# A change to a kernel

A Trainium2 kernel in raw Bass. Each change is traced through the code before it is run; then its result is given, and at the end why.

## The inputs

From the reference program:

~~~python
kernel_name = 'mk_seq_preln_d2_jaxref_r8_7530a3'
~~~

The reference program's inputs, by name, type and shape:

~~~text
L0_attn_h: float32 [4, 1024, 128]
L0_attn_Wqvk: float32 [128, 384]
L0_attn_Wo: float32 [128, 128]
L0_ffn_router_w: float32 [128, 8]
L0_ffn_gate_proj: float32 [8, 128, 352]
L0_ffn_up_proj: float32 [8, 128, 352]
L0_ffn_down_proj: float32 [8, 352, 128]
L1_attn_w_q: float32 [128, 128]
L1_attn_w_k: float32 [128, 32]
L1_attn_w_v: float32 [128, 32]
L1_attn_w_o: float32 [128, 128]
L1_attn_g: float32 [128]
L1_ffn_W1: float32 [128, 512]
L1_ffn_b1: float32 [512]
L1_ffn_quantum_phases: float32 [512]
L1_ffn_quantum_weights_real: float32 [512]
L1_ffn_quantum_weights_imag: float32 [512]
L1_ffn_W2: float32 [512, 128]
L1_ffn_b2: float32 [128]
~~~

## The kernel

This version passes the check below. Parts that the changes do not touch are left out, as marked.

~~~python
from contextlib import ExitStack
import numpy as np
import concourse.bass as bass
from concourse import mybir
F32 = mybir.dt.float32
I32 = mybir.dt.int32
BF16 = mybir.dt.bfloat16
ALU = mybir.AluOpType
ACT = mybir.ActivationFunctionType
AX = mybir.AxisListType.X
P = 128
B, S, D = 4, 1024, 128
H, HD, KV = 16, 8, 4
T = B * S // P
GT = 4
NG = T // GT
GW = GT * P
E, F0 = 8, 352
FCH = [(0, 128), (128, 128), (256, 96)]
F0P = 384
NGRP = 2
GU = NG // NGRP
TILES = (2 * GU * GW + E * (P - 1)) // P
CAP = GU * GW
# ... lines 25 to 31 stand in the diff
RMS_EPS = float(np.finfo(np.float32).eps)
SCALE = 1.0 / float(np.sqrt(D))
MASKED = -1e30
NQ = B * 4
# ... lines 36 to 39 left out
PR = 8
HALF = 512
TWO_PI = 2.0 * np.pi
# ... lines 43 to 47 left out
AT_ONE = 1
class Chain:
    def __init__(self, eng, sem, own_wait=False):
        self.eng, self.sem, self.start, self.n, self.own_wait = eng, sem, 0, 0, own_wait
    def done(self, ins):
        self.n += 1
        ins.then_inc(self.sem, 1)
        self.eng.wait_ge(self.sem, self.start + self.n)
        if self.own_wait:
            self.eng.nop(nofuse=True)
class Heads:
# ... lines 59 to 72 left out
    def order(self, letters):
        out, count, borrowed = [], dict.fromkeys("abpmsctn", 0), []
        for at, letter in enumerate(letters):
# ... lines 76 to 91 left out
            else:
                kind = {"n": "ON", "s": "MC"}[letter]
# ... lines 94 to 101 left out
EARLY = {
    "tensor": [{}, {1: (0, 0), 3: (0, 1), 6: (0, 2), 7: (1, 0), 9: (1, 1)}],
# ... lines 104 to 147 stand in the diff
          W1, b1, phases, w_real, w_imag, W2, b2, rope, out):
    q_parts = [nc.dram_tensor(f"q_parts{l}", (SPL, P, B * S), BF16, kind="Internal").ap() for l in range(2)]
    k_parts = [nc.dram_tensor(f"k_parts{l}", (SPL, r, B * S), BF16, kind="Internal").ap()
               for l, r in enumerate((P, KV * HD))]
    dispatch = [nc.dram_tensor(f"dispatch{g}", ((E + 1) * CAP, ROW), F32, kind="Internal").ap() for g in range(NGRP)]
# ... lines 153 to 155 left out
    with ExitStack() as ctx:
        def sb(name, shape, dt=F32):
            return ctx.enter_context(nc.sbuf_tensor(name, shape, dt))
        def sem(name):
            return ctx.enter_context(nc.semaphore(name))
# ... lines 161 to 163 left out
        Q = sb("Q", [P, SLOTS, 4, S], BF16)
        K = sb("K", [P, SLOTS, 4, S], BF16)
        V = sb("V", [P, SLOTS, 8, 4 * (HD + 1)])
        probs = sb("probs", [P, PR, HALF])
# ... lines 168 to 173 left out
        spare = Q[:, :, :, :].rearrange("p s j n -> p (s j n)").bitcast(F32)
        hT_all = spare[:, 0:B * S]
        def part(at, *dims):
            n = int(np.prod(dims))
            flat = spare[:, at:at + n]
            if len(dims) == 3:
# ... lines 180 to 189 stand in the diff
        hid, arg, turns = (spare_k[:, n * FC * GW:(n + 1) * FC * GW].rearrange("p (c n) -> p c n", c=FC)
                           for n in range(3))
# ... lines 192 to 239 left out
        exped = sb("exped", [P, 2, GT, E])
        rank = sb("rank", [P, GU, GT, E])
# ... lines 242 to 248 left out
        mv_r = sb("mv_r", [P, NG, GT, 2])
# ... lines 250 to 254 left out
        index = sb("index", [P, GU, 2, GT], I32)
# ... lines 256 to 258 left out
        t_expert = sb("t_expert", [P, TILES])
# ... lines 260 to 263 left out
        expert_of = sb("expert_of", [P, NGRP, TILES], I32)
        skip = sb("skip", [P, NGRP, TILES], I32)
        meta = sb("meta", [P, TS, 2])
        target = sb("target", [P, TS], I32)
        lower = sb("lower", [P, E, E])
        rc = sb("rc", [P, GT, E])
        r1 = sb("r1", [P, GT])
        r2 = sb("r2", [P, GT])
# ... lines 272 to 282 left out
        ps = ctx.enter_context(nc.psum_tensor("ps", [P, 8, 512], F32))
# ... lines 284 to 288 left out
        x_in = [sem(f"x_in{b}") for b in range(B)]
        wqvk_in, w_in = sem("wqvk_in"), sem("w_in")
        consts, k_ones = sem("consts"), sem("k_ones")
        rstd_first = sem("rstd_first")
        vec, pool_own = sem("vector_own"), sem("gpsimd_own")
# ... lines 294 to 299 left out
        s = [{n: sem(f"{n}{l}") for n in names} for l in range(2)]
        for l in range(2):
            s[l]["parts_written"] = [sem(f"parts_written{l}_{half}") for half in range(2)]
        loaded = [[sem(f"loaded{l}_{k}") for k in range(SLOTS)] for l in range(2)]
        pre = {n: sem("pre_" + n) for n in
               ("turned", "copied", "small", "small_read", "stats", "rstd", "normed", "exped", "picked", "indexed",
                "tables")}
        scattered = [sem(f"scattered{v}") for v in range(GU)]
# ... lines 308 to 314 stand in the diff
              ("attn_staged", "a_turned", "a_ready", "wo_out", "added", "stats", "rstd", "normed", "turned", "h_ready",
               "hidden", "arg", "hid", "turns", "reduced", "sine", "mixed", "relu", "y_out", "y_ready", "stored")}
        theta = {n: sem("theta_" + n) for n in ("reduced", "sines")}
# ... lines 318 to 334 left out
        def _(sp):
            for b in range(B):
                tiles = slice(b * BT, (b + 1) * BT)
                sp.dma_start(x[:, tiles, :], x_dram[:, tiles, :]).then_inc(x_in[b], 16)
            for semaphore in starting:
                sp.sem_inc(semaphore, 1)
            sp.sem_inc(ff["y_out"], FC)
            def load_tile(g, t):
                n = TILES * g + t
                k = n % TS
                if t == 0:
                    sp.wait_ge(pre["tables"], g + 1)
                    for v in range(GU):
                        sp.wait_ge(scattered[v], 16 * 2 * GT * (g + 1))
                if n >= TS:
                    sp.wait_ge(ex["turned"], n - TS + 1)
                    sp.wait_ge(ex["y_ready"], n - TS + 1)
                    sp.wait_ge(ex["target"], n - TS + 1)
                row = sp.value_load(row_of[0:1, g, t:t + 1], min_val=0, max_val=(E + 1) * CAP - P)
                expert = sp.value_load(expert_of[0:1, g, t:t + 1], min_val=0, max_val=E - 1)
                sp.dma_start(x_tile[:, k, :], dispatch[g][bass.ds(row, P), 0:D]).then_inc(tile_in[k], 16)
                sp.dma_start(meta[:, k, :], dispatch[g][bass.ds(row, P), bass.ds(expert * 2 + D, 2)])\
                    .then_inc(tile_in[k], 16)
            def load_back(u):
# ... lines 359 to 366 stand in the diff
                sp.dma_start(y_in[:, par, :, :, :], tokens_of[:, u * GT:(u + 1) * GT, :, :]).then_inc(y_loaded[par], 16)
            for l in range(2):
                sl = s[l]
                def load(b, q):
                    for a in range(SPL):
                        heads = q_parts[l][a, :, bass.ts(b, S)].rearrange("(h i) n -> i h n", i=HD)
                        heads = heads[:, 4 * q:4 * q + 4, :] if l == 0 else heads[:, q:H:KV, :]
                        for r in range(SPL):
                            row = (a * SPL + r) * HD
                            sp.dma_start(Q[row:row + HD, q, :, :], heads).then_inc(loaded[l][q], 16)
                            keys = k_parts[l][r, :, bass.ts(b, S)].rearrange("(h i) n -> i h n", i=HD)
                            keys = keys[:, 4 * q:4 * q + 4, :] if l == 0 else keys[:, q:q + 1, :]
                            sp.dma_start(K[row:row + HD, q, 0:keys.shape[1], :], keys).then_inc(loaded[l][q], 16)
                    w = (HD + 1) * (4 if l == 0 else 1)
                    sp.dma_start(V[:, q, :, 0:w], v1[:, bass.ts(b, 8), w * q:w * q + w]).then_inc(loaded[l][q], 16)
                def negmax_rows(q, g):
                    sp.wait_ge(sl["negmaxT_ready"], g + 1)
                    sp.dma_start(Q[CROSS:KROWS, q, :, :].rearrange("c j (i n) -> c (j i) n", n=P),
                                 negmaxT[:, :]).then_inc(sl["negmax_rows"], 16)
                sp.wait_ge(k_ones, 2)
                sp.wait_ge(sl["v_taken"], 2 + AT_ONE)
                for half in range(2):
                    sp.wait_ge(sl["parts_written"][half], 32)
                for q in range(2):
                    load(0, q)
                sp.wait_ge(sl["v_taken"], NG + AT_ONE)
# ... lines 393 to 420 left out
        def _(pool):
# ... lines 422 to 450 left out
            def inverse(ready, done, u, tmp=rtmp[:, :], var=mv[:, :, 1], to=rstd[:, :]):
                pool.wait_ge(ready, u + 1)
# ... lines 453 to 479 stand in the diff
                for b in range(B):
                    pool.wait_ge(s[0]["stats_ready"], b + 1)
# ... lines 482 to 486 left out
            def inverse_rms(u):
                pool.wait_ge(s[1]["stats_ready"], u + 1)
                apart(pool)
                var = mv1[:, :, 1]
                own.done(pool.tensor_scalar(rtmp1[:, :], var, LN_EPS, 1.0, ALU.add, ALU.mult))
                own.done(pool.tensor_tensor(rms[:, :], rtmp1[:, :], power[:, :], ALU.pow))
                own.done(pool.tensor_tensor(rtmp1[:, :], var, rms[:, :], ALU.mult))
                own.done(pool.tensor_tensor(rtmp1[:, :], rtmp1[:, :], rms[:, :], ALU.mult))
                own.done(pool.tensor_scalar(rtmp1[:, :], rtmp1[:, :], RMS_EPS, 1.0, ALU.add, ALU.mult))
                own.done(pool.tensor_tensor(rtmp1[:, :], rtmp1[:, :], power[:, :], ALU.pow))
                own.done(pool.tensor_tensor(rstd_all[:, bass.ts(u, GT)], rms[:, :], rtmp1[:, :], ALU.mult))
                pool.sem_inc(s[1]["rstd_ready"], 1)
            def write_parts(l):
                sl = s[l]
                rows_k = P if l == 0 else KV * HD
# ... lines 502 to 507 stand in the diff
                        pool.dma_start(k_parts[l][:, :, bass.ts(u, GW)].rearrange("c p n -> p c n"),
                                       parts[0:rows_k, half, 1, :, :]).then_inc(sl["parts_written"][half], 16)
# ... lines 510 to 515 left out
            for n in range(NGRP * (E + 1) * CAP // (FILL * P)):
                g, c = n % NGRP, n // NGRP
                pool.wait_ge(s[0]["attn_done"], n + 1 + AT_ONE)
                place_of = dispatch[g][c * FILL * P:(c + 1) * FILL * P, :].rearrange("(p r) w -> p (r w)", p=P)
                pool.dma_start(place_of, some).then_inc(filled, 16)
            pool.wait_ge(filled, 16 * NGRP * (E + 1) * CAP // (FILL * P))
            for step in range(LAST):
                route(0, step)
            pool.wait_ge(s[0]["attn_done"], 2 * NQ + AT_ONE)
# ... lines 525 to 527 left out
            for g in range(NGRP):
                for t in range(TILES):
                    if g == 0:
                        route(1, t)
                    elif t in TAKE:
                        inverse_rms(TAKE.index(t))
                    if g or t >= 2:
# ... lines 535 to 542 stand in the diff
                apart(pool)
                own.done(pool.tensor_scalar(turns[:, c, :], arg[:, c, :], 1.0, ROUND, ALU.mult, ALU.add))
                pool.tensor_scalar(turns[:, c, :], turns[:, c, :], -ROUND, 1.0,
                                   ALU.add, ALU.mult).then_inc(ff["turns"], 1)
            def add_b2(u):
                pool.wait_ge(ff["stored"], 16 * u + AT_ONE)
# ... lines 549 to 568 left out
        def _(pe):
            def turn(src, bank, done):
                for k in range(GT):
                    last = pe.transpose(ps[:, bank, k * P:(k + 1) * P], src[:, k, :], ident[:, :])
                last.then_inc(done, 1)
            def project(l):
# ... lines 575 to 581 left out
                def turned(u, half):
# ... lines 583 to 609 left out
            def attention(l):
                sl, hd = s[l], LAYERS[l]
                G, nB = hd.G, 4 * hd.G
                rows = HD + 1
# ... lines 614 to 692 left out
                def batch(b, final):
                    for q in range(4):
# ... lines 695 to 697 left out
                        for ev in hd.events:
# ... lines 699 to 714 left out
                            elif ev[0] == "PV":
                                pv(g, q, ev[1])
                                if final and q == 3 and l == 0:
                                    pe.wait_ge(sl["max_done"], 32 * NQ)
                                    route(0, ev[1])
                                elif final and q == 3 and ev[1] in EARLY["tensor"][l]:
                                    pe.wait_ge(sl["max_done"], 32 * NQ)
                                    ff_prepare(*EARLY["tensor"][l][ev[1]], early=True)
                            elif ev[0] == "MT" and more_1:
                                free(ev[2], g)
                                pe.wait_ge(sl["attn_done"], 2 * g + ev[3] + AT_ONE)
                                negmax_turn(g + 1, turn_bank(ev[2]))
                            elif ev[0] == "OT":
                                free(ev[2], g)
                                pe.wait_ge(sl["attn_done"], 2 * g + ev[1] + AT_ONE)
                                pe.wait_ge(sl["negmaxT_ready"], g + 1 + (ev[3] if more_1 else 0))
                                out_turn(g, ev[1], turn_bank(ev[2]))
                pe.wait_ge(sl["rest_done"] if l == 0 else sl["qk_sb"], 2 * NG + AT_ONE)
                pe.wait_ge(sl["v_taken"], NG + AT_ONE)
# ... lines 734 to 736 left out
                pe.wait_ge(sl["attn_done"], 2 * NQ + AT_ONE)
            def route(g, step):
# ... lines 739 to 760 stand in the diff
                    elif kind == "PF":
                        v = u % GU
                        pe.wait_ge(pre["picked"], u + 1)
# ... lines 764 to 769 left out
                    last.then_inc(pre["small"], 1)
            def turn_tile(n):
                k = n % TS
                pe.wait_ge(tile_in[k], 32 * (n // TS + 1))
                if n >= 1:
                    pe.wait_ge(ex["h_ready"], n)
# ... lines 776 to 793 stand in the diff
                    pe.wait_ge(ex["mul"], n - 1)
                pe.matmul(ps[:, 2 + par, 0:F0], hT_tile[:, par, :],
                          wu[:, bass.ds(expert, 1), :].rearrange("p a f -> p (a f)"),
                          start=True, stop=True).then_inc(ex["up"], 1)
            def turn_acts(n):
                pe.wait_ge(ex["mul"], n + 1)
                if n >= 1:
                    pe.wait_ge(ex["act_ready"], n)
# ... lines 802 to 810 stand in the diff
                    pe.wait_ge(ex["y_ready"], n)
                for c, (f, w) in enumerate(FCH):
                    last = pe.matmul(ps[:, 5, P:2 * P], actsT[0:w, n % 2, c, :],
                                     wd[0:w, c, bass.ds(expert, 1), :].rearrange("p a d -> p (a d)"),
                                     start=(c == 0), stop=(c == len(FCH) - 1))
# ... lines 816 to 837 stand in the diff
                    pe.wait_ge(ff["attn_staged"], u + 1)
# ... lines 839 to 859 left out
            def ff_out(u, c):
                pe.wait_ge(ff["relu"], FC * u + c + 1)
                if c == 0:
                    pe.wait_ge(ff["y_ready"], u + AT_ONE)
# ... lines 864 to 905 left out
        def _(act):
# ... lines 907 to 911 left out
            def project(l):
                sl = s[l]
                nh = H if l == 0 else KV
                rows = (P, P if l == 0 else KV * HD)
# ... lines 916 to 925 left out
                def body(v, half, more):
# ... lines 927 to 929 left out
                    for n in range(2):
# ... lines 931 to 934 left out
                        else:
                            act.wait_ge(sl["qk_sb"], 2 * u + n + 1 + AT_ONE)
                            src = qk32[0:r, n, :]
                        act.activation(parts[0:r, half, n, 0, :], src, ACT.Copy).then_inc(sl["hi_done"], 1)
                    act.wait_ge(sl["v_out"], u + 1)
                    act.activation(v1[:, bass.ts(u, GT), 0:nh * (HD + 1)]
                                   .rearrange("p t (h i) -> p t h i", i=HD + 1)[:, :, :, 0:HD],
                                   ps[:, 4 * half + 3, 0:GT * nh * HD].rearrange("p (t h i) -> p t h i", t=GT, i=HD),
                                   ACT.Copy).then_inc(sl["v_taken"], 1)
                    for n in range(2):
                        r = rows[n]
                        act.wait_ge(sl["rest_done"], 2 * u + n + 1 + AT_ONE)
                        act.activation(parts[0:r, half, n, 1, :], rest[0:r, n, :], ACT.Copy)\
                            .then_inc(sl["mid_done"], 1)
                    if more:
# ... lines 950 to 955 stand in the diff
                    for half in range(2):
# ... lines 957 to 959 left out
            def attention(l):
                sl, hd = s[l], LAYERS[l]
                G, nB = hd.G, 4 * hd.G
                def negmax_copy(g, bank):
# ... lines 964 to 966 left out
                    act.activation(negmaxT[:, :], ps[0:SPL * 32, bank, 0:P // 2].bitcast(BF16),
                                   ACT.Copy).then_inc(sl["negmaxT_ready"], 1)
                negmax_copy(0, turn_bank(1))
                def batch(b, final):
                    for q in range(4):
                        g = 4 * b + q
                        for ev in hd.events:
                            if ev[0] == "B":
# ... lines 975 to 980 left out
                                act.activation(probs[:, (4 * m + j) % PR, c:HALF], ps[:, B_BANKS[(4 * m + j) % 3], c:HALF],
                                               ACT.Exp, scale=SCALE).then_inc(sl["exp_done"], 1)
# ... lines 983 to 995 left out
            def route(g, step):
# ... lines 997 to 1011 stand in the diff
                act.wait_ge(ex["turned"], n + 1)
# ... lines 1013 to 1016 left out
            def gate_tile(n):
                act.wait_ge(ex["gate"], n + 1)
                if n >= 2:
# ... lines 1020 to 1031 stand in the diff
                for n in range(NGRP * TILES):
                    if n >= 3:
# ... lines 1034 to 1045 left out
            def ff_prepare(u, stage, early=False):
                first, third = (1, 1) if early else (0, 7)
                if stage == 0:
                    act.wait_ge(ff["a_turned"], u + 1 + AT_ONE)
                    act.activation(aT[:, :], ps[:, first, :], ACT.Copy).then_inc(ff["a_ready"], 1)
                else:
                    act.wait_ge(ff["turned"], u + 1)
                    act.activation(hT_all[:, bass.ts(u, GW)], ps[:, third, :], ACT.Copy).then_inc(ff["h_ready"], 1)
# ... lines 1054 to 1061 left out
            def hidden(u, c):
# ... lines 1063 to 1065 left out
                act.activation(arg[:, c, :], ps[:, 2 + c, :], ACT.Identity, bias=argb[:, c:c + 1],
                               scale=0.1 / TWO_PI).then_inc(ff["arg"], 1)
# ... lines 1068 to 1099 left out
        def _(dve):
# ... lines 1101 to 1139 left out
            def project(l):
                sl = s[l]
                rows = (P, P if l == 0 else KV * HD)
# ... lines 1143 to 1164 left out
                def body(u, half, more):
                    src = [ps[0:rows[n], 4 * half + 1 + n, :] for n in range(2)]
                    if l == 1:
                        for n, out_sem in enumerate(("q_out", "k_out")):
                            dve.wait_ge(sl[out_sem], u + 1)
                            dve.wait_ge(sl["rest_done"], 2 * u + AT_ONE)
                            dve.tensor_tensor(qk32[0:rows[n], n, :], src[n], ropeT[0:rows[n], half * GW:(half + 1) * GW],
                                              ALU.mult).then_inc(sl["qk_sb"], 1)
# ... lines 1173 to 1175 left out
                    dve.wait_ge(sl["split_done"], 2 * u + AT_ONE)
# ... lines 1177 to 1180 left out
                    for n in range(2):
                        dve.wait_ge(sl["mid_done"], 2 * u + n + 1)
                        dve.tensor_tensor(parts[0:rows[n], half, n, 2, :], rest[0:rows[n], n, :],
                                          parts[0:rows[n], half, n, 1, :], ALU.subtract).then_inc(sl["split_done"], 1)
# ... lines 1185 to 1188 left out
                norm(1)
                if l == 0:
# ... lines 1191 to 1196 stand in the diff
            def attention(l):
                sl, hd = s[l], LAYERS[l]
                def row_max(quad, j, i, par):
# ... lines 1200 to 1214 left out
                def normalise_out(g, b, q, h, bank):
                    dve.wait_ge(sl["o_turned"], 2 * g + h + 1 + AT_ONE)
# ... lines 1217 to 1228 left out
                def batch(b, final):
                    for q in range(4):
                        g = 4 * b + q
                        more_1, more_2 = not (final and q == 3), not (final and q >= 2)
                        for ev in hd.events:
# ... lines 1234 to 1243 left out
                            elif ev[0] == "PV" and final and q == 3 and ev[1] in EARLY["vector"][l]:
                                dve.wait_ge(sl["attn_done"], 2 * 4 + AT_ONE)
# ... lines 1246 to 1251 left out
            def over_e(a):
                return a.unsqueeze(2).broadcast_to([P, GT, E])
# ... lines 1254 to 1256 left out
            def add_out(u, n, second):
                dve.wait_ge(pre["small"], n + 1)
                xs = x[:, u * GT:(u + 1) * GT, :]
                tell(dve.tensor_tensor(xs, xs, ps[:, second, :].rearrange("p (t d) -> p t d", t=GT), ALU.add),
                     pre["small_read"], n + 1)
                statistics(u, pre["stats"], mv_r[:, u, :, :])
            def norm_rows(u):
# ... lines 1264 to 1272 stand in the diff
                dve.wait_ge(pre["small"], n + 1)
                lg = ps[:, second, 0:GT * E].rearrange("p (t e) -> p t e", t=GT)
                own.done(dve.tensor_reduce(r1[:, :], lg, AX, ALU.max))
                if u >= 2:
# ... lines 1277 to 1286 stand in the diff
                mine = rc[:, :, :].unsqueeze(3).broadcast_to([P, GT, E, E])
                other = rc[:, :, :].unsqueeze(2).broadcast_to([P, GT, E, E])
                dve.tensor_tensor(cmp1[:, :, :, :], other, mine, ALU.is_gt)
# ... lines 1290 to 1304 stand in the diff
                    own.done(dve.tensor_copy(count[:, v, 0, :], count[:, v - 1, GT, :]))
                for k in range(GT):
                    last = dve.tensor_tensor(count[:, v, k + 1, :], count[:, v, k, :], picked[:, v, k, :], ALU.add)
                    if k + 1 < GT:
                        own.done(last)
                tell(last, pre["picked"], u + 1)
# ... lines 1311 to 1316 stand in the diff
                for choice in range(2):
                    own.done(dve.scalar_tensor_tensor(chosen[:, choice, :, :], rank[:, v, :, :], float(choice),
# ... lines 1319 to 1329 stand in the diff
                own.done(dve.tensor_scalar(tiles_of[:, :], tiles_of[:, :], ROUND, None, ALU.add))
                own.done(dve.tensor_scalar(tiles_of[:, :], tiles_of[:, :], ROUND, None, ALU.subtract))
                own.done(dve.tensor_tensor(pick_e[:, 0:E, :], upto[:, :, :],
                                           tiles_of[:, :].unsqueeze(1).broadcast_to([P, E, E]), ALU.mult))
# ... lines 1334 to 1340 stand in the diff
                own.done(dve.tensor_scalar(t_first[:, :], t_first[:, :], float(P), None, ALU.mult))
                dve.scalar_tensor_tensor(row_of[:, g, :], t_expert[:, :], float(CAP), t_first[:, :], ALU.mult, ALU.add)
                own.done(dve.tensor_tensor(pick_e[:, :, :], over_t(e_iota[:, :]), over_tile(t_expert[:, :]), ALU.is_equal))
                own.done(dve.tensor_tensor(pick_e[:, :, :], pick_e[:, :, :], over_t(total[:, :]), ALU.mult))
                own.done(dve.tensor_reduce(t_count[:, :], pick_e[:, :, :], AX, ALU.add))
                own.done(dve.scalar_tensor_tensor(t_row[:, :], t_first[:, :], p_iota[:, 0:1], t_count[:, :],
                                                  ALU.add, ALU.is_ge))
                dve.tensor_scalar(skip[:, g, :], t_row[:, :], SKIP, None, ALU.mult).then_inc(pre["tables"], 1)
# ... lines 1349 to 1367 stand in the diff
                dve.wait_ge(ex["up"], n + 1)
                if n >= 2:
# ... lines 1370 to 1377 left out
                    .then_inc(ex["act_ready"], 1)
            def aim(n):
# ... lines 1380 to 1386 stand in the diff
                par = u % 2
                xs = x[:, u * GT:(u + 1) * GT, :]
                dve.wait_ge(y_loaded[par], 16 * (u // 2 + 1))
                own.done(dve.tensor_tensor(xs, xs, y_in[:, par, :, 0, :], ALU.add))
                tell(dve.tensor_tensor(xs, xs, y_in[:, par, :, 1, :], ALU.add), y_taken, u + 1)
                statistics_rms(u)
            def experts():
                for n in range(NGRP * TILES):
# ... lines 1395 to 1404 left out
                        phases_terms()
                    if t == SINES + 6:
# ... lines 1407 to 1414 stand in the diff
                for k in range(GT):
                    last = dve.bn_stats(stats[:, k, :], x[:, u * GT + k, :])
# ... lines 1417 to 1421 left out
                dve.tensor_copy(mv_all[:, bass.ts(u, GT), :], mv1[:, :, :]).then_inc(s[1]["stats_ready"], 1)
            def ff_prepare(u, stage, early=False):
                second = 3 if early else 1
                if stage == 0:
                    dve.wait_ge(ff["a_turned"], u + AT_ONE)
                    dve.tensor_copy(tokens[:, :, :], attn[:, bass.ts(u, GT), :]).then_inc(ff["attn_staged"], 1)
# ... lines 1428 to 1432 left out
                else:
                    dve.wait_ge(ff["stats"], u + 1)
                    if not isinstance(u, int) or u > 0:
                        dve.wait_ge(ff["turned"], u)
# ... lines 1437 to 1492 left out
def kernel(**inputs):
# ... lines 1494 to 1497 left out
    for name, a in [(n, inputs[n]) for n in _INS] + [("rope", rope_table())]:
# ... lines 1499 to 1501 left out
        args.append(nc.dram_tensor(f"in_{name}_dram", a.shape, mybir.dt.from_np(a.dtype), kind="ExternalInput").ap())
# ... lines 1503 to 1506 left out
~~~

## The check

Each version is built for the chip and then run in the instruction-level simulator with its race detector on. The run must end, and the outputs must be finite and agree with the reference within bounds. A version can fail by a data race, a semaphore race, a deadlock, NaN or inf, wrong values, a read of memory that it has not written, or a refusal by the build. The simulator fills memory that was never written with NaN and refuses most reads of bytes that still belong to an earlier tile. The race detector takes semaphore waits and drains, with what follows from them, as order. Queue order serves between TensorE's matmuls and transposes, except in the row-tile case below; on another engine it does not order a compute instruction's write after an earlier compute instruction's read, whatever the distance. It also counts as data races, when nothing orders them, two engines on one PSUM bank and 32-partition quadrant, reads included; two matmuls from different row tiles of one tiling mode into one bank and quadrant; and two Pool instructions in which different Q7 cores both read or both write the same 16 partitions, the cores being counted from each operand's start partition. A wait on an engine's compute instruction covers its earlier compute instructions. Most reads of SBUF or PSUM bytes last written under another tensor's name are refused, padding included.

## Change 1, to the kernel above

~~~diff
--- before.py
+++ after.py
@@ -25,7 +25,8 @@
 ROW = D + 2 * E
 SKIP = float(2 ** 30)
 FILL = 16
-TS = 4
+TS = 8
+YS = 4
 F1 = 512
 FC = F1 // P
 LN_EPS = 1e-5
@@ -104,44 +105,41 @@
     "vector": [{}, {0: (0, 0), 3: (0, 1), 5: (0, 2), 6: (1, 0), 9: (1, 1), 11: (1, 2)}],
     "scalar": [{}, {2: (0, 0), 7: (0, 1), 8: (1, 0)}],
 }
-def steps(offsets, every, group, end):
-    table = {}
-    for v in range(GU):
-        for kind, offset in offsets:
-            table.setdefault(every * v + offset, []).append((kind, group * GU + v))
-    if end:
-        table.setdefault(end[1], []).append((end[0], group))
+def steps(table, offsets, starts):
+    for kind, offset in offsets:
+        for u, start in starts.items():
+            table.setdefault(start + offset, []).append((kind, u))
     return table
+FIRST = {0: 0, 1: 1, 2: 2, 3: 3, 4: 9, 5: 10}
+LATE = {6: 0, 7: 4}
 ROUTE = {
-    "tensor": [steps([("T2", 5), ("WO", 2), ("T1", 0), ("LG", 6), ("PF", 9)], 1, 0, ("TOT", 13)),
-               steps([("T2", 5), ("WO", 2), ("T1", 1), ("LG", 6), ("PF", 10)], 3, 1, ("TOT", 21))],
-    "vector": [steps([("NORM", 4), ("ADD", 2), ("SH", 6), ("RK", 8), ("IDX", 9)], 1, 0, ("TAB", 14)),
-               steps([("NORM", 4), ("ADD", 2), ("SH", 6), ("RK", 8), ("IDX", 10)], 3, 1, ("TAB", 22))],
-    "scalar": [steps([("CP2", 6), ("CP1", 1), ("EX", 7)], 1, 0, None),
-               steps([("CP2", 5), ("CP1", 1), ("EX", 7)], 3, 1, None)],
-    "gpsimd": [steps([("RS", 2), ("SC", 10)], 1, 0, None), steps([("RS", 2), ("SC", 10)], 3, 1, None)],
+    "tensor": [steps({13: [("TOT", 0)]}, [("WO", 2), ("T2", 5), ("T1", 0), ("LG", 6), ("PF", 9)], FIRST),
+               steps({20: [("TOT", 1)]}, [("T1", 1), ("WO", 2), ("T2", 6), ("LG", 7), ("PF", 12)], LATE)],
+    "vector": [steps({13: [("TA", 0), ("TB", 0)]}, [("ADD", 2), ("NORM", 4), ("SH", 6), ("RA", 8), ("RB", 8), ("RC", 8), ("IDX", 9)], FIRST),
+               steps({21: [("TA", 1)], 22: [("TB", 1)]},
+                     [("ADD", 3), ("NORM", 5), ("SH", 8), ("RA", 9), ("RB", 10), ("RC", 11), ("IDX", 13)], LATE)],
+    "scalar": [steps({}, [("CP2", 6), ("CP1", 1), ("EX", 7)], FIRST),
+               steps({}, [("CP1", 1), ("CP2", 6), ("EX", 8)], LATE)],
+    "gpsimd": [steps({}, [("RS", 2), ("SA", 10), ("SB", 10)], FIRST),
+               steps({1: [("SA", 4)], 3: [("SB", 4)], 5: [("SA", 5)], 7: [("SB", 5)], 14: [("SA", 6)], 16: [("SB", 6)],
+                      19: [("SA", 7)], 21: [("SB", 7)]}, [("RS", 3)], LATE)],
 }
-LAST = 24
-SINES = 24
-BACK, TAKE = (5, 8, 11, 14), (8, 11, 14, 17)
+for step, found in ROUTE["gpsimd"][0].items():
+    ROUTE["gpsimd"][0][step] = [(kind, u) for kind, u in found if kind == "RS" or u < GU]
+LAST = 26
+SINES = 26
+BACK, TAKE = (10, 13, 16, 19), (13, 16, 19, 22)
 def numbers(engine, kinds):
-    tables, n = [], 0
-    for g in range(NGRP):
-        table = {}
-        for step in sorted(ROUTE[engine][g]):
-            for ev in ROUTE[engine][g][step]:
-                if ev[0] in kinds:
-                    table[ev], n = n, n + 1
-        tables.append(table)
-    return tables
+    order = [ev for table in ROUTE[engine] for step in sorted(table) for ev in table[step] if ev[0] in kinds]
+    return {ev: n for n, ev in enumerate(order)}
 TURNS = numbers("tensor", ("T1", "T2"))
 SMALL = numbers("tensor", ("WO", "LG", "PF", "TOT"))
-READS = numbers("vector", ("ADD", "SH", "IDX", "TAB"))
+READS = numbers("vector", ("ADD", "SH", "IDX", "TA"))
 COPIES = numbers("scalar", ("CP1", "CP2"))
-for g in range(NGRP):
-    assert [n for n in SMALL[g].values()] == [n for n in READS[g].values()]
-    assert [({"WO": "ADD", "LG": "SH", "PF": "IDX", "TOT": "TAB"}[k], u) for k, u in SMALL[g]] == list(READS[g])
-    assert [({"T1": "CP1", "T2": "CP2"}[k], u) for k, u in TURNS[g]] == list(COPIES[g])
+assert [({"WO": "ADD", "LG": "SH", "PF": "IDX", "TOT": "TA"}[k], u) for k, u in SMALL] == list(READS)
+assert [({"T1": "CP1", "T2": "CP2"}[k], u) for k, u in TURNS] == list(COPIES)
+EARLY_TURNS = len(FIRST) * 2
+EARLY_SMALL = len(FIRST) * 3 + 1
 LAYERS = [Heads(True, ORDERS[0]), Heads(False, ORDERS[1])]
 QUAD_LOADS = 2 * SPL * SPL + 1
 def build(nc, h_in, Wqvk, Wo0, router_w, gate_proj, up_proj, down_proj, w_q, w_k, w_v, w_o, g_rms,
@@ -180,10 +178,11 @@
                 return flat.rearrange("p (a b c) -> p a b c", a=dims[0], b=dims[1])
             return flat.rearrange("p (a b) -> p a b", a=dims[0])
         y_in = spare[:, 0:4 * GW].rearrange("p (a t k d) -> p a t k d", a=2, t=GT, k=2)
-        rows = part(0, GU, GT, ROW)
+        rows = [part(0, GU, GT, ROW), probs[:, :, :].rearrange("p s n -> p (s n)")[:, 0:GU * GT * ROW]
+                .rearrange("p (a b c) -> p a b c", a=GU, b=GT)]
         gated, acts, hT_tile = part(2304, 2, F0), part(3008, 2, F0P), part(3776, 2, P)
         actsT = part(5248, 2, len(FCH), P)
-        x_tile, y_tile = part(6144, TS, P), part(6656, TS, P)
+        x_tile, y_tile = part(6144, TS, P), part(4096, YS, P)
         done_e, pick_e = part(7168, TILES, E), part(7168 + TILES * E, TILES, E)
         act1 = spare[:, B * S:B * S + FC * GW].rearrange("p (c n) -> p c n", c=FC)
         spare_k = K[:, :, :, :].rearrange("p s j n -> p (s j n)").bitcast(F32)
@@ -308,7 +307,7 @@
         ex = {n: sem("ex_" + n) for n in
               ("turned", "h_ready", "gate", "up", "silu", "mul", "act_turned", "act_ready", "down", "y_ready", "target", "padded")}
         tile_in = [sem(f"tile_in{k}") for k in range(TS)]
-        tile_out = [sem(f"tile_out{k}") for k in range(TS)]
+        tile_out = [sem(f"tile_out{k}") for k in range(YS)]
         y_loaded = [sem(f"y_loaded{par}") for par in range(2)]
         y_taken, filled = sem("y_taken"), sem("filled")
         ff = {n: sem("ff_" + n) for n in
@@ -359,8 +358,8 @@
                 par = u % 2
                 if u % GU == 0:
                     last = TILES * (u // GU + 1)
-                    for k in range(TS):
-                        sp.wait_ge(tile_out[k], 16 * len(range(k, last, TS)))
+                    for k in range(YS):
+                        sp.wait_ge(tile_out[k], 16 * len(range(k, last, YS)))
                 if u >= 2:
                     sp.wait_ge(y_taken, u - 1)
                 tokens_of = returned.rearrange("(t p k) d -> p t k d", p=P, k=2)
@@ -453,27 +452,26 @@
                 apart(pool)
                 own.done(pool.tensor_scalar(tmp, var, LN_EPS, 1.0, ALU.add, ALU.mult))
                 pool.tensor_tensor(to, tmp, power[:, :], ALU.pow).then_inc(done, 1)
-            def scatter_rows(u):
+            def scatter_rows(u, choice):
                 v = u % GU
                 pool.wait_ge(pre["indexed"], u + 1)
                 apart(pool)
-                for choice in range(2):
-                    for k in range(GT):
-                        at = bass.IndirectOffsetOnAxis(ap=index[:, v, choice, k:k + 1], axis=0)
-                        pool.indirect_dma_start(dispatch[u // GU][:, :], at, rows[:, v, k, :], None)\
-                            .then_inc(scattered[v], 16)
+                for k in range(GT):
+                    at = bass.IndirectOffsetOnAxis(ap=index[:, v, choice, k:k + 1], axis=0)
+                    pool.indirect_dma_start(dispatch[u // GU][:, :], at, rows[u // GU][:, v, k, :], None)\
+                        .then_inc(scattered[v], 16)
             def route(g, step):
                 for kind, u in ROUTE["gpsimd"][g].get(step, ()):
                     if kind == "RS":
                         inverse(pre["stats"], pre["rstd"], u, rtmp_r[:, u, :], mv_r[:, u, :, 1], rstd_r[:, u, :])
                     else:
-                        scatter_rows(u)
+                        scatter_rows(u, 0 if kind == "SA" else 1)
             def scatter_tile(n):
-                k = n % TS
+                k = n % YS
                 pool.wait_ge(ex["y_ready"], n + 1)
                 pool.wait_ge(ex["target"], n + 1)
                 apart(pool)
-                at = bass.IndirectOffsetOnAxis(ap=target[:, k:k + 1], axis=0)
+                at = bass.IndirectOffsetOnAxis(ap=target[:, n % TS:n % TS + 1], axis=0)
                 pool.indirect_dma_start(returned[:, :], at, y_tile[:, k, :], None,
                                         bounds_check=2 * B * S - 1, oob_is_err=False).then_inc(tile_out[k], 16)
             def inverse_of_batches():
@@ -502,6 +500,8 @@
                 for v in range(NG // 2):
                     for half in range(2):
                         u = 2 * v + half
+                        if l == 1 and len(TAKE) + u < NG:
+                            inverse_rms(len(TAKE) + u)
                         pool.wait_ge(sl["split_done"], 2 * u + 2 + AT_ONE)
                         pool.dma_start(q_parts[l][:, :, bass.ts(u, GW)].rearrange("c p n -> p c n"),
                                        parts[:, half, 0, :, :]).then_inc(sl["parts_written"][half], 16)
@@ -535,8 +535,6 @@
                         scatter_tile(TILES * g + t - 2)
             for n in range(NGRP * TILES - 2, NGRP * TILES):
                 scatter_tile(n)
-            for u in range(len(TAKE), NG):
-                inverse_rms(u)
             write_parts(1)
             def turn_counts(u, c):
                 pool.wait_ge(ff["arg"], FC * u + c + 1 + AT_ONE)
@@ -739,22 +737,22 @@
                 first, second = ((1, 3), (6, 7))[g]
                 for kind, u in ROUTE["tensor"][g].get(step, ()):
                     if kind in ("T1", "T2"):
-                        pe.wait_ge(pre["copied"], TURNS[g][kind, u])
+                        pe.wait_ge(pre["copied"], TURNS[kind, u])
                         if kind == "T1":
                             pe.wait_ge(s[0]["attn_done"], 2 * 4 * (u // 2 + 1) + AT_ONE)
                             turn(attn[:, u * GT:(u + 1) * GT, :], first, pre["turned"])
                         else:
                             pe.wait_ge(pre["normed"], u + 1)
-                            turn(rows[:, u % GU, :, 0:D], first, pre["turned"])
+                            turn(rows[u // GU][:, u % GU, :, 0:D], first, pre["turned"])
                         continue
-                    pe.wait_ge(pre["small_read"], SMALL[g][kind, u])
+                    pe.wait_ge(pre["small_read"], SMALL[kind, u])
                     if kind == "WO":
-                        pe.wait_ge(pre["copied"], TURNS[g]["T1", u] + 1)
+                        pe.wait_ge(pre["copied"], TURNS["T1", u] + 1)
                         for k in range(GT):
                             last = pe.matmul(ps[:, second, k * D:(k + 1) * D], aT[:, k * P:(k + 1) * P], wo0[:, :],
                                              start=True, stop=True)
                     elif kind == "LG":
-                        pe.wait_ge(pre["copied"], TURNS[g]["T2", u] + 1)
+                        pe.wait_ge(pre["copied"], TURNS["T2", u] + 1)
                         for k in range(GT):
                             last = pe.matmul(ps[:, second, k * E:(k + 1) * E], hT[:, k * P:(k + 1) * P], wr[:, :],
                                              start=True, stop=True)
@@ -776,18 +774,18 @@
                 if n >= 4:
                     pe.wait_ge(ex["y_ready"], n - 3)
                 pe.transpose(ps[:, 5, 0:P], x_tile[:, k, :], ident[:, :]).then_inc(ex["turned"], 1)
-            def gate_tile(n):
+            def expert_for(n):
                 g, t = n // TILES, n % TILES
-                par = n % 2
                 if t == 0:
                     pe.wait_ge(pre["tables"], g + 1)
-                expert = pe.value_load(expert_of[0:1, g, t:t + 1], min_val=0, max_val=E - 1)
+                return pe.value_load(expert_of[0:1, g, t:t + 1], min_val=0, max_val=E - 1)
+            def gate_tile(n, expert):
+                par = n % 2
                 pe.wait_ge(ex["h_ready"], n + 1)
                 if n >= 2:
                     pe.wait_ge(ex["silu"], n - 1)
                 pe.matmul(ps[:, par, 0:F0], hT_tile[:, par, :], wg[:, bass.ds(expert, 1), :].rearrange("p a f -> p (a f)"),
                           start=True, stop=True).then_inc(ex["gate"], 1)
-                return expert
             def up_tile(n, expert):
                 par = n % 2
                 if n >= 2:
@@ -802,9 +800,7 @@
                 for c in range(len(FCH)):
                     last = pe.transpose(ps[:, 4, c * P:(c + 1) * P], acts[:, n % 2, c * P:(c + 1) * P], ident[:, :])
                 last.then_inc(ex["act_turned"], 1)
-            def down_tile(n):
-                g, t = n // TILES, n % TILES
-                expert = pe.value_load(expert_of[0:1, g, t:t + 1], min_val=0, max_val=E - 1)
+            def down_tile(n, expert):
                 pe.wait_ge(ex["act_ready"], n + 1)
                 pe.wait_ge(ex["h_ready"], min(n + 4, NGRP * TILES))
                 if n >= 1:
@@ -816,22 +812,27 @@
                 last.then_inc(ex["down"], 1)
             def experts():
                 pe.wait_ge(ex["padded"], 1)
+                pe.wait_ge(pre["copied"], EARLY_TURNS)
+                pe.wait_ge(pre["small_read"], EARLY_SMALL)
                 turn_tile(0)
-                for n in range(NGRP * TILES):
-                    expert = gate_tile(n)
-                    if n + 1 < NGRP * TILES:
+                last = NGRP * TILES
+                expert = {0: expert_for(0)}
+                for n in range(last):
+                    gate_tile(n, expert[n])
+                    if n + 1 < last:
                         turn_tile(n + 1)
-                    up_tile(n, expert)
+                    up_tile(n, expert[n])
+                    if n + 1 < last:
+                        expert[n + 1] = expert_for(n + 1)
                     if n >= 1:
                         turn_acts(n - 1)
                     if n >= 2:
-                        down_tile(n - 2)
+                        down_tile(n - 2, expert.pop(n - 2))
                     if n < TILES:
                         route(1, n)
-                n = NGRP * TILES
-                turn_acts(n - 1)
-                down_tile(n - 2)
-                down_tile(n - 1)
+                turn_acts(last - 1)
+                down_tile(last - 2, expert[last - 2])
+                down_tile(last - 1, expert[last - 1])
             def ff_prepare(u, stage, early=False):
                 first, second, third = (1, 3, 1) if early else (0, 1, 7)
                 if stage == 0:
@@ -950,6 +951,9 @@
                         input_of(u + 2, half)
                 for half in range(2):
                     input_of(half, half)
+                if l == 1:
+                    for k in range(YS):
+                        act.wait_ge(tile_out[k], 16 * len(range(k, NGRP * TILES, YS)))
                 for half in range(2):
                     body(0, half, True)
                 for v in range(NG // 2 - 2):
@@ -997,15 +1001,15 @@
                 first = (1, 6)[g]
                 for kind, u in ROUTE["scalar"][g].get(step, ()):
                     if kind == "EX":
-                        act.wait_ge(pre["small_read"], READS[g]["SH", u] + 1)
+                        act.wait_ge(pre["small_read"], READS["SH", u] + 1)
                         if u >= 2:
                             act.wait_ge(pre["picked"], u - 1)
                         act.activation(exped[:, u % 2, :, :], shifted[:, u % 2, :, :], ACT.Exp).then_inc(pre["exped"], 1)
                         continue
-                    act.wait_ge(pre["turned"], COPIES[g][kind, u] + 1)
+                    act.wait_ge(pre["turned"], COPIES[kind, u] + 1)
                     if u >= 1:
                         before = {"CP1": "WO", "CP2": "LG"}[kind], u - 1
-                        act.wait_ge(pre["small"], SMALL[(u - 1) // GU][before] + 1)
+                        act.wait_ge(pre["small"], SMALL[before] + 1)
                     act.activation((aT if kind == "CP1" else hT)[:, :], ps[:, first, :], ACT.Copy)\
                         .then_inc(pre["copied"], 1)
             def take_tile(n):
@@ -1020,12 +1024,12 @@
                     act.wait_ge(ex["mul"], n - 1)
                 act.activation(gated[:, n % 2, :], ps[:, n % 2, 0:F0], ACT.Silu).then_inc(ex["silu"], 1)
             def weigh_tile(n):
-                k = n % TS
+                k = n % YS
                 act.wait_ge(ex["down"], n + 1)
-                act.wait_ge(tile_in[k], 32 * (n // TS + 1))
-                if n >= TS:
-                    act.wait_ge(tile_out[k], 16 * (n // TS))
-                act.activation(y_tile[:, k, :], ps[:, 5, P:2 * P], ACT.Copy, scale=meta[:, k, 1:2])\
+                act.wait_ge(tile_in[n % TS], 32 * (n // TS + 1))
+                if n >= YS:
+                    act.wait_ge(tile_out[k], 16 * (n // YS))
+                act.activation(y_tile[:, k, :], ps[:, 5, P:2 * P], ACT.Copy, scale=meta[:, n % TS, 1:2])\
                     .then_inc(ex["y_ready"], 1)
             def experts():
                 take_tile(0)
@@ -1191,6 +1195,8 @@
                     dve.wait_ge(sl["rstd_ready"], B - 1 + AT_ONE)
                 for v in range(NG // 2 - 1):
                     for half in range(2):
+                        if l == 1 and len(TAKE) + 2 * v + half < NG:
+                            combine(len(TAKE) + 2 * v + half)
                         body(2 * v + half, half, True)
                 for half in range(2):
                     body(NG - 2 + half, half, False)
@@ -1264,9 +1270,9 @@
                 v = u % GU
                 dve.wait_ge(pre["rstd"], u + 1)
                 if u >= GU:
-                    dve.wait_ge(scattered[v], 16 * 2 * GT)
+                    dve.wait_ge(s[0]["attn_done"], 2 * NQ + AT_ONE)
                 for k in range(GT):
-                    last = dve.tensor_scalar(rows[:, v, k, 0:D], x[:, u * GT + k, :], mv_r[:, u, k, 0:1],
+                    last = dve.tensor_scalar(rows[u // GU][:, v, k, 0:D], x[:, u * GT + k, :], mv_r[:, u, k, 0:1],
                                              rstd_r[:, u, k:k + 1], ALU.subtract, ALU.mult)
                 last.then_inc(pre["normed"], 1)
             def shift_logits(u, n, second):
@@ -1277,10 +1283,10 @@
                     dve.wait_ge(pre["exped"], u - 1)
                 tell(dve.tensor_tensor(shifted[:, u % 2, :, :], lg, over_e(r1[:, :]), ALU.subtract),
                      pre["small_read"], n + 1)
-            def rank_experts(u):
-                par, v = u % 2, u % GU
+            def compare_experts(u):
+                par = u % 2
                 dve.wait_ge(pre["exped"], u + 1)
-                probs_e, ranks = exped[:, par, :, :], rank[:, v, :, :]
+                probs_e = exped[:, par, :, :]
                 own.done(dve.tensor_reduce(r1[:, :], probs_e, AX, ALU.add))
                 own.done(dve.reciprocal(r2[:, :], r1[:, :]))
                 own.done(dve.tensor_tensor(rc[:, :, :], probs_e, over_e(r2[:, :]), ALU.mult))
@@ -1290,15 +1296,20 @@
                 own.done(dve.tensor_tensor(cmp2[:, :, :, :], other, mine, ALU.is_equal))
                 own.done(dve.tensor_tensor(cmp2[:, :, :, :], cmp2[:, :, :, :],
                                            lower[:, :, :].unsqueeze(1).broadcast_to([P, GT, E, E]), ALU.mult))
+            def rank_experts(u):
+                v = u % GU
+                ranks = rank[:, v, :, :]
                 own.done(dve.tensor_tensor(cmp1[:, :, :, :], cmp1[:, :, :, :], cmp2[:, :, :, :], ALU.add))
                 own.done(dve.tensor_reduce(ranks, cmp1[:, :, :, :], AX, ALU.add))
                 dve.tensor_scalar(picked[:, v, :, :], ranks, 2.0, None, ALU.is_lt)
                 tokens_of = token2[:, u * GT:(u + 1) * GT].unsqueeze(2).broadcast_to([P, GT, E])
-                dve.tensor_tensor(rows[:, v, :, D::2].bitcast(I32), ranks, tokens_of, ALU.add)
+                dve.tensor_tensor(rows[u // GU][:, v, :, D::2].bitcast(I32), ranks, tokens_of, ALU.add)
                 own.done(dve.scalar_tensor_tensor(rc[:, :, :], ranks, 2.0, rc[:, :, :], ALU.is_lt, ALU.mult))
                 own.done(dve.tensor_reduce(r1[:, :], rc[:, :, :], AX, ALU.add))
                 own.done(dve.reciprocal(r2[:, :], r1[:, :]))
-                dve.tensor_tensor(rows[:, v, :, D + 1::2], rc[:, :, :], over_e(r2[:, :]), ALU.mult)
+                dve.tensor_tensor(rows[u // GU][:, v, :, D + 1::2], rc[:, :, :], over_e(r2[:, :]), ALU.mult)
+            def count_picks(u):
+                v = u % GU
                 if v == 0:
                     own.done(dve.memset(count[:, v, 0, :], 0.0))
                 else:
@@ -1311,6 +1322,8 @@
             def place_rows(u, n, second):
                 v = u % GU
                 dve.wait_ge(pre["small"], n + 1)
+                if u >= GU:
+                    dve.wait_ge(scattered[v], 16 * 2 * GT)
                 before = ps[:, second, 0:GT * E].rearrange("p (t e) -> p t e", t=GT)
                 tell(dve.tensor_tensor(place[:, :, :], before, e_base[:, :].unsqueeze(1).broadcast_to([P, GT, E]), ALU.add),
                      pre["small_read"], n + 1)
@@ -1319,11 +1332,11 @@
                                                       place[:, :, :], ALU.is_equal, ALU.mult))
                 own.done(dve.tensor_reduce(index_f[:, :, :], chosen[:, :, :, :], AX, ALU.add))
                 dve.tensor_copy(index[:, v, :, :], index_f[:, :, :]).then_inc(pre["indexed"], 1)
-            def tile_table(g, n, second):
-                def over_t(a):
-                    return a.unsqueeze(1).broadcast_to([P, TILES, E])
-                def over_tile(a):
-                    return a.unsqueeze(2).broadcast_to([P, TILES, E])
+            def over_t(a):
+                return a.unsqueeze(1).broadcast_to([P, TILES, E])
+            def over_tile(a):
+                return a.unsqueeze(2).broadcast_to([P, TILES, E])
+            def tile_experts(g, n, second):
                 dve.wait_ge(pre["small"], n + 1)
                 tell(dve.tensor_copy(total[:, :], ps[:, second, 0:E]), pre["small_read"], n + 1)
                 own.done(dve.tensor_scalar(tiles_of[:, :], total[:, :], P / 2 - 0.5, 1.0 / P, ALU.add, ALU.mult))
@@ -1334,7 +1347,8 @@
                 own.done(dve.tensor_reduce(tiles_to[:, :], pick_e[:, 0:E, :], AX, ALU.add))
                 own.done(dve.tensor_tensor(done_e[:, :, :], over_tile(t_iota[:, :]), over_t(tiles_to[:, :]), ALU.is_ge))
                 own.done(dve.tensor_reduce(t_expert[:, :], done_e[:, :, :], AX, ALU.add))
-                dve.tensor_scalar(expert_of[:, g, :], t_expert[:, :], float(E - 1), None, ALU.min)
+                own.done(dve.tensor_scalar(expert_of[:, g, :], t_expert[:, :], float(E - 1), None, ALU.min))
+            def tile_rows(g):
                 own.done(dve.tensor_tensor(pick_e[:, :, :], done_e[:, :, :], over_t(tiles_of[:, :]), ALU.mult))
                 own.done(dve.tensor_reduce(t_first[:, :], pick_e[:, :, :], AX, ALU.add))
                 own.done(dve.tensor_tensor(t_first[:, :], t_iota[:, :], t_first[:, :], ALU.subtract))
@@ -1349,19 +1363,25 @@
             def route(g, step):
                 second = (3, 7)[g]
                 for kind, u in ROUTE["vector"][g].get(step, ()):
-                    n = READS[g].get((kind, u))
+                    n = READS.get((kind, u))
                     if kind == "ADD":
                         add_out(u, n, second)
                     elif kind == "NORM":
                         norm_rows(u)
                     elif kind == "SH":
                         shift_logits(u, n, second)
-                    elif kind == "RK":
+                    elif kind == "RA":
+                        compare_experts(u)
+                    elif kind == "RB":
                         rank_experts(u)
+                    elif kind == "RC":
+                        count_picks(u)
                     elif kind == "IDX":
                         place_rows(u, n, second)
+                    elif kind == "TA":
+                        tile_experts(u, n, second)
                     else:
-                        tile_table(g, n, second)
+                        tile_rows(u)
             def multiply(n):
                 par = n % 2
                 dve.wait_ge(ex["silu"], n + 1)
@@ -1380,7 +1400,7 @@
                 g, t, k = n // TILES, n % TILES, n % TS
                 dve.wait_ge(tile_in[k], 32 * (n // TS + 1))
                 if n >= TS:
-                    dve.wait_ge(tile_out[k], 16 * (n // TS))
+                    dve.wait_ge(tile_out[n % YS], 16 * (len(range(n % YS, n - TS + 1, YS))))
                 dve.tensor_tensor(target[:, k:k + 1], meta[:, k, 0:1].bitcast(I32), skip[:, g, t:t + 1], ALU.bitwise_or)\
                     .then_inc(ex["target"], 1)
             def combine(u):
@@ -1407,8 +1427,6 @@
                         phases_coefficient()
                 take_acts(NGRP * TILES - 1)
                 aim(NGRP * TILES - 1)
-                for u in range(len(TAKE), NG):
-                    combine(u)
             def statistics_rms(u):
                 dve.wait_ge(s[1]["rstd_ready"], u + AT_ONE)
                 apart(dve)
~~~

### Trace

**Step 1. The hunks in order.**
- TS becomes 8 (x_tile, meta, target, tile_in). YS=4 covers y_tile and tile_out.
- `steps` takes start tables: groups 0..5 run in route 0, except Pool's scatters (SA, SB) of groups 4 and 5, which run in route 1 with groups 6 and 7. BACK and TAKE move later. The numbering is global.
- `rows` becomes a list whose second entry is a view of `probs`. y_tile moves to float 4096 of `spare`.
- load_back waits on YS semaphores. The scatter is split into SA and SB. scatter_tile uses two indices.
- Pool: `inverse_rms(4..7)` moves into `write_parts(1)`.
- PE: renumbered waits, `expert_for` hoisted, EARLY waits added.
- ACT: tile_out waits in project(1), weigh_tile with two indices.
- DVE: `combine(4..7)` moves into project(1). norm_rows waits on attn_done, place_rows on scattered. The rank and table functions are split. aim gets a new wait.

**Step 2. Sizes.** NG=8, GU=4, GW=512, TILES=39. In floats of `spare`:
- rows[0] 0..2304, gated ..3008, acts ..3776, hT_tile ..4032
- y_tile 4096..4608, actsT 5248..6016, x_tile 6144..7168
- done_e and pick_e 7168..7792

None of these overlap. The second rows view takes 2304 of the 4096 floats of probs, under the name probs. Whether an unseen part sits in 4608..5248 does not matter here.

**Step 3. Do the numberings agree?** The PE small order in route 0 is WO0-3, LG0-3, PF0, PF1, WO4, PF2, WO5, PF3, TOT0, LG4, LG5, PF4, PF5, which is 19 entries. DVE gives ADD0-3, SH0-3, IDX0, IDX1, ADD4, IDX2, ADD5, IDX3, TA0, SH4, SH5, IDX4, IDX5, which matches. Turns are T1 0-3, T2 0-3, T1 4, T1 5, T2 4, T2 5, which is 12, and the copies agree. EARLY_TURNS=12 and EARLY_SMALL=19 are right. The largest route 0 step is 19, below LAST=26.

**Step 4. Can route 0 deadlock?** T1_4 at step 9 waits copied>=8 (CP2_3) and attn_done>=25, which is batch 2, already complete. CP1_4 waits for WO3. WO4 waits small_read>=10, which IDX1 gives. NORM4 is at step 13 and waits attn_done>=33, and T2_4 is at step 14. The steps taken inside the last attention quad follow PV indices. The EARLY keys reach 11, and causal tiling gives 12 PV events, so 13 and 14 appear to come after the quad. The loop that runs them is left out. On Pool, step 11 has RS4 before SA1, and SA0 needs only indexed>=1. No cycle appears.

**Step 5. Is probs free for rows[1]?** DVE's first write to it follows `dve.wait_ge(s[0]["attn_done"], 2 * NQ + AT_ONE)`, which follows the last output turn and so the PV reads. Layer 1's exps come after SP's scattered waits for g=1, by way of tile_in. The index buffer is reused by IDX4..7. Its reader is held by `dve.wait_ge(scattered[v], 16 * 2 * GT)` in place_rows, ahead of the copy into index. That covers the wait removed from norm_rows.

**Step 6. Tile rings.** For n=8, the SP reload of slot 0 waits turned, y_ready and target >=1. weigh_tile(4) waits tile_out[0]>=16, which is tile 0. aim(8) waits tile_out[0] >= 16*len(range(0,1,4)) = 16, also tile 0. For n=41, aim waits tile_out[1] >= 16*len(range(1,34,4)) = 144, meaning tiles 1..33. Tile 37's scatter needs weigh_tile(37), which waited for tile 33, so the increments arrive in order. For n=77, the count of range(1,70,4) is 18, through tile 69. The rings hold.

**Step 7. load_back and TAKE.** load_back(0) waits 10, 10, 10, 9 completions, which is tiles 0..38. load_back(2), at t=16, waits y_taken>=1, and combine(0) is at t=13, so DVE does not depend on later tiles. No cycle.

**Step 8. Moved combine and inverse_rms: progress.** DVE runs combine(4), body(0), combine(5), body(1), combine(6), body(2), combine(7), body(3). statistics_rms(6) waits rstd_ready>=7, so inverse_rms(5) must be done. Pool does that at its u=1, after split_done>=3 from body(0). statistics_rms(7) needs inverse_rms(6), at Pool u=2, after body(1). No deadlock.

**Step 9. Moved combine: who reuses y_in?** `y_in = spare[:, 0:4 * GW]` is floats 0..2048 of Q, exactly the bytes of Q slot 0 (4*1024 bf16). Formerly combine(4..7) all ended before DVE began project(1), so every split_done, and thus every parts_written, followed the last y_in read. Now only combine(4) and combine(5) precede body(1).

SP for l=1 runs `sp.wait_ge(sl["v_taken"], 2 + AT_ONE)`, then `sp.wait_ge(sl["parts_written"][half], 32)` for both halves, then `load(0, q)` for q=0, 1. The value 32 is two DMAs per half, so only u=0 and u=1 are written. Those DMAs need split_done 3 and 5, from body(0) and body(1).

`sp.dma_start(Q[row:row + HD, q, :, :], heads)` with q=0 then writes all of slot 0 on the head rows. On DVE, combine(6) comes after body(1) and reads `y_in[:, 0, ...]`, and combine(7) comes after body(2) and reads `y_in[:, 1, ...]`.

**Step 10. Does another wait order them?** load_back(7) waits y_taken>=6, which is combine(5). v_taken>=3 is ACT's second V copy, which depends on inputs 0 and 1. k_ones is unrelated. The new ACT tile_out waits concern the scatters, not y_in. None implies y_taken 7 or 8. The SP DMA filling y_in for u=6 or 7 and the later load into Q[0] may also overlap as two writes: the Trainium skill's DMA page says that two DMAs through the same engine are unordered without a semaphore wait. SP lines 393 to 420 are left out. A y_taken wait there would close this, but the printed lines show none, and the old order did not need one.

**Step 11. Remaining places.** PE holds expert registers for a few tiles, which is small. weigh_tile reads meta[n%8] after tile_in. y_tile in slot 2 is covered by load_back(4)'s tile_out waits, which precede the l=1 loads on SP.

**Step 12. Weighing.** Numbering, rings and progress close. The y_in bytes are left open: combine(6) and combine(7) read, and load_back(7) fills, floats that load(0, 0) of layer 1 overwrites after waiting only for groups 0 and 1. The forecast is a data race on Q slot 0 between DVE's y_in reads and SP's Q loads, with an unseen wait on SP as the main doubt.

Verdict before the run: it fails with a data race (chance of passing: 34 in 100).

### Result

The version failed with a data race.

~~~text
RaceCondition: Single-core race (core 0)
WRITE(Q) without proper synchronization with prior op READ(Q) which is DVE instruction #1466, but this WRITE is only synchronized with DVE instructions through #1465. The current op is SDMA packets on HWDGE queue of SP (qSPDynamicHW) engines 0,1,2,3,4,5,6,7 (#488 on engine 0).
Prior Instruction I-30721 : DVE TensorTensor wait:S[y_loaded0]>=64 out=[dt.float32@x_set+3072:[[4096, 128], [1, 512]]] in=[dt.float32@x_set+3072:[[4096, 128], [1, 512]], dt.float32@Q_set:[[8192, 128], [256, 4], [1, 128]]] op=AluOpType.add  update:S[vector_own]++1
Current Instruction I-3175 :  SP DMACopy wait:S[parts_written1_1]>=32 out=[dt.bfloat16@Q_set:[[16384, 8], [1024, 4], [1, 1024]]] in=[dt.bfloat16@q_parts1_set:[[4096, 8], [131072, 4], [1, 1024]]] queue=qSPDynamicHW mode=Copy oob_is_err=True cce_op=AluOpType.bypass single_packet=False ant_dge_precooked=True  update:S[loaded1_0]+=16
~~~

## Trying a fix

Step 9 found it. DVE #1466, with `y_loaded0>=64` and `x_set+3072`, is the first addition of `combine(6)`; I-3175 is layer 1's `load(0, 0)` into Q. SP must wait for `y_taken` at `NG`, which covers `combine(7)` and the y_in fills too.

~~~diff
--- before.py
+++ after.py
@@ -387,4 +387,6 @@
                 for half in range(2):
                     sp.wait_ge(sl["parts_written"][half], 32)
+                if l == 1:
+                    sp.wait_ge(y_taken, NG)
                 for q in range(2):
                     load(0, q)
~~~

Each `combine` raises `y_taken` once in its second addition, so 8 covers every read of y_in and, through `y_loaded`, every fill. The moved combines stay in place. `combine(7)` needs bodies 0 to 2 and `inverse_rms(6)`, neither of which appears to need a layer 1 load, so a deadlock is unlikely. The chief risk is a second fault in the left-out projection lines or in another reused buffer. Chance of passing: 83 in 100.

The patched version passed the check.

The run confirms that waiting for all eight combines closes the reported race without a deadlock; the patched version was not run on a chip. It cures the fault and keeps the moved combines. The wait also holds the slot 1 load and the K and V loads of both slots, which do not share y_in's bytes, and gives up their overlap with `body(2)`. "SP must wait" names one choice: finishing every combine before `body(1)` would also order the bytes, but Pool's `inverse_rms` calls would then have to move ahead too. `statistics_rms(7)` waits for `inverse_rms(6)`, which Pool now issues only after it has waited for the `split_done` of `body(1)`, so moving the combines alone would deadlock.

## Why change 1 failed

The deciding rule, from the code and the message, is that a wait on a compute instruction (here `split_done`, by way of `parts_written`) covers that instruction and the earlier compute instructions of its engine, not a later one. Before the change all combines ended before `body(0)`, so the `parts_written` waits protected these bytes too. The engines run independently per the Trainium skill, so a chip could read Q data as expert outputs (not run).

The trace in hindsight. The forecast was right, and step 9 decided it. Step 10 rested on left-out SP lines; the message shows that no wait there ordered `combine(6)` before the load. Its second concern, the y_in fill for group 6 or 7 against the Q load, is not in the message; in the patched version the `y_taken` wait orders those fills before the load as well. Step 4 inferred the 12 PV events and left the loop after the quad unseen; the patched version keeps that route and ran to the end, so no deadlock arose there.

To carry over. When a consumer is moved later among work whose semaphores release a reload, list every buffer name that shares its bytes, and check that a wait ahead of the reload covers the moved read, for instance by counting that read itself or a later compute instruction of its engine.
